# A change to a kernel

A Trainium2 kernel in raw Bass. Each change is traced through the code before it is run; then its result is given, and at the end why.

## The inputs

From the reference program:

~~~python
kernel_name = 'mk_early_fusion_d2_tok_img256_r4_d71518'
~~~

The reference program's inputs, by name, type and shape:

~~~text
x: float32 [16, 3, 128, 128]
txt: float32 [16, 128, 64]
L0_tok_W: float32 [64, 768]
L0_tok_b: float32 [64]
L0_attn_Wq: float32 [512, 64]
L0_attn_Wk: float32 [64, 64]
L0_attn_Wv: float32 [64, 64]
L0_attn_Wo: float32 [64, 512]
L0_ffn_Wg: float32 [64, 8]
L0_ffn_bg: float32 [8]
L0_ffn_W1: float32 [8, 64, 128]
L0_ffn_b1: float32 [8, 128]
L0_ffn_W2: float32 [8, 128, 64]
L0_ffn_b2: float32 [8, 64]
L1_attn_slow_W: float32 [1296, 64]
L1_attn_out_W: float32 [64, 256]
L1_attn_ln_g: float32 [64]
L1_attn_ln_b: float32 [64]
L1_ffn_attention_mask: float32 [8, 1, 1, 1024]
L1_ffn_wr: float32 [64, 1]
L1_ffn_br: float32 [1]
L1_ffn_w1: float32 [64, 256]
L1_ffn_b1: float32 [256]
L1_ffn_w2: float32 [256, 64]
L1_ffn_b2: float32 [64]
~~~

## The kernel

This version passes the check below. Parts that the changes do not touch are left out, as marked.

~~~python
import concourse.bass as bass
from concourse import mybir
from contextlib import ExitStack
F32 = mybir.dt.float32
F32R = mybir.dt.float32r
ALU = mybir.AluOpType
ACT = mybir.ActivationFunctionType
AXL = mybir.AxisListType
IMAGES, CHANNELS, SIDE, PATCH = 16, 3, 128, 16
GRID = SIDE // PATCH
D = 64
SEQ = GRID * GRID + 128
P = 128
TILES = IMAGES * SEQ // P
HEADS = 8
PAIRS = HEADS // 2
EXPERTS, HIDDEN = 8, 128
DH = 32
UNITS = 12
BOTH = 2 * UNITS
ROW = BOTH * DH
FFN_HIDDEN = 256
KEPT = SEQ // 2 - 1
EPS = 1e-5
def token_mixer_kernel(nc, x, txt, tok_W, tok_b, Wq, Wk, Wv, Wo, Wg, bg, W1, b1, W2, b2, slow_W, out_W,
                       ln_g, ln_b, wr, br, w1, fb1, w2, fb2, out):
    ctx = ExitStack()
    with ctx:
        ps = ctx.enter_context(nc.psum_tensor("ps", [P, 8, 512], F32))
        class Place:
            def __init__(self):
                self.stack = ExitStack()
            def __call__(self, name, shape, dtype=F32):
                return self.stack.enter_context(nc.sbuf_tensor(name, shape, dtype))
# ... lines 35 to 99 left out
        beats = moe("beats", [P, TILES, EXPERTS, EXPERTS])[:, :, :, :]
        hid = [moe(f"hid{i}", [P, 512])[:, :] for i in range(4)]
        ysel = [moe(f"ysel{i}", [P, EXPERTS, D])[:, :, :] for i in range(2)]
        ysum = moe("ysum", [P, D])[:, :]
        moe.stack.close()
        early.stack.close()
        fast = Place()
        KK = fast("keys", [P, IMAGES, ROW])[:, :, :]
        UU = fast("values", [P, IMAGES, ROW])[:, :, :]
        prod = fast("prod", [P, IMAGES, ROW])[:, :, :]
        GRAM_ROWS = [prod[:, 3 * i:3 * i + 3, :] for i in range(2)]
        SUM_ROWS = [prod[:, 6 + 2 * i:8 + 2 * i, :] for i in range(3)]
        COEF_ROWS = prod[:, 12:16, :]
        o_tok = prod[:, 0:2, :].rearrange("p a r -> p (a r)").rearrange("p (t d) -> p t d", d=D)
        xT = fast("xT", [D, TILES * P])
        QE = fast("QE", [P, UNITS, 2, DH])
        relu_qk = fast("relu_qk", [P, UNITS, 2 * DH])
        exp_qk = fast("exp_qk", [P, UNITS, 2 * DH])
        beta = [fast(f"beta{i}", [P, UNITS, 2]) for i in range(2)]
        top = fast("top", [P, UNITS])
        rk_top = fast("rk_top", [P, UNITS])
        ksum = fast("ksum", [P, BOTH])
        qsum = fast("qsum", [P, BOTH])
        hs = [fast(f"hs{i}", [P, UNITS, DH]) for i in range(2)]
        hsT = fast("hsT", [P, 2, SEQ])
        fast.stack.close()
        late = Place()
        xTH3 = late("xTH3", [P, TILES * P], F32R)
# ... lines 128 to 141 left out
        def sem(name):
            return ctx.enter_context(nc.semaphore(name))
# ... lines 144 to 150 left out
        vec = sem("vec")
        var_ready, std_ready = sem("var_ready"), sem("std_ready")
        norm_ready = sem("norm_ready")
        tr_ready, tr_evac_a, tr_evac_v = sem("tr_ready"), sem("tr_evac_a"), sem("tr_evac_v")
        qp_ready, qp_evac, score_ready, max_ready, exp_done, wos_ready, g_ready, g_evac, mix_ready, mix_used = (
            sem(n) for n in ("qp_ready", "qp_evac", "score_ready", "max_ready", "exp_done", "wos_ready", "g_ready",
                             "g_evac", "mix_ready", "mix_used"))
        rinv_set, q_high, v_ready, v_evac = (sem(n) for n in ("rinv_set", "q_high", "v_ready", "v_evac"))
        gate_ready, mask_ready, maskT_ready, maskT_evac, bias_ready, bias_used = (
            sem(n) for n in ("gate_ready", "mask_ready", "maskT_ready", "maskT_evac", "bias_ready", "bias_used"))
        up_ready, gelu_done, down_done, y_used, y_vec = (
            sem(n) for n in ("up_ready", "gelu_done", "down_done", "y_used", "y_vec"))
        proj_ready, raw_ready, rk_in, rk_exp, pre_used, hs_ready, soft_in, soft_exp, hsT_ready, hsT_evac, mixo_ready, mixo_used = (
            sem(n) for n in ("proj_ready", "raw_ready", "rk_in", "rk_exp", "pre_used", "hs_ready", "soft_in",
                             "soft_exp", "hsT_ready", "hsT_evac", "mixo_ready", "mixo_used"))
        keys_ready, gram_prod, gram_used, prod_ready, summed, u_sum, u_evac = (
            sem(n) for n in ("keys_ready", "gram_prod", "gram_used", "prod_ready", "summed", "u_sum", "u_evac"))
        wcol_ready, rank_vec, fup_ready, fgelu_done, fdown_ready, fy_vec, out_ready, stored = (
            sem(n) for n in ("wcol_ready", "rank_vec", "fup_ready", "fgelu_done", "fdown_ready", "fy_vec",
                             "out_ready", "stored"))
        fy_free = sem("fy_free")
        def wait(eng, s, value):
            if not (isinstance(value, int) and value <= 0):
                eng.wait_ge(s, value)
        def in_range(s):
            return not isinstance(s, int) or 0 <= s < IMAGES
        def attention_loop(eng, step):
            for s in range(4):
                step(s, s % 2, s // 2)
            with eng.Fori(2, IMAGES // 2 - 1) as q:
                for e in range(2):
                    step(q * 2 + e, e, q)
            for s in range(IMAGES - 2, IMAGES + 2):
                step(s, s % 2, s // 2)
        class Steps:
            def __init__(self, eng, s):
                self.eng, self.s, self.base, self.n = eng, s, 0, 0
            def then(self, ins):
                ins.then_inc(self.s, 1)
                self.n += 1
                self.eng.wait_ge(self.s, self.base + self.n)
        SLOW_BANKS = (0, 1, 4)
        SCALE = float(D // HEADS) ** -0.5
        def chunk(n):
            return (2 * (n // 3) - n % 3) % 3
        def columns(n, half):
            hd, r = 2 * (n // 3) + half, (n % 3 + half) % 3
            return (8 * r + hd - chunk(n)) // 3
        FEATURES = 5 * DH + 2
        units = ps[:, 0:2, 0:3 * FEATURES].rearrange("p b (s f) -> p b s f", s=3)
        gram = ps[:, 2, 0:IMAGES * BOTH].rearrange("p (t r) -> p t r", r=BOTH)
        coef = ps[:, 3, 0:IMAGES * BOTH].rearrange("p (t r) -> p t r", r=BOTH)
        HALF_ROW = ROW // 2
        U_BANK, HS_BANK, OUT_BANK = 4, 6, 7
        def bs(a, i):
            return a[:, 6 * i:6 * i + 6, :].rearrange("p (b s) f -> p b s f", s=3)
        def sum_chunks(n):
            return (n + 1) // 2
        def gram_chunks(n):
            return (n + 2) // 3
        def sums_before(t, reading):
            n = sum(sum_chunks(i) + sum_chunks(i + 1) for i in range(t))
            return n + sum_chunks(t) if reading else n
        def grams_before(t):
            return sum(gram_chunks(i) for i in range(1, t))
        def f32(a):
            return a.bitcast(F32)
        block = ctx.enter_context(nc.Block())
        @block.sync
        def _(sp):
            sp.dma_start(tokW_raw[:, :], tok_W).then_inc(ld_tok, 16)
            pix_v = pixels[:, :].rearrange("p (n i w) -> p n i w", n=IMAGES, i=GRID)
            for n in range(IMAGES):
                for k in range(CHANNELS):
                    sp.dma_start(pix_v[PATCH * k:PATCH * k + PATCH, n, :, :], x[n, k, :, :].rearrange("(i y) w -> y i w", y=PATCH))\
# ... lines 226 to 240 left out
        def _(pool):
            pool.memset(ident[:, :], 0.0).then_inc(ident_set, 1)
            pool.wait_ge(ident_set, 1)
            pool.affine_select(out=ident[:, :], in_=ident[:, :], compare_op=ALU.not_equal, fill=1.0, base=0,
                               pattern=[[-1, P]], channel_multiplier=1).then_inc(ident_set, 1)
            for c in range(8):
                pool.dma_start(b2rep[8 * c:8 * c + 8, :], b2).then_inc(ld_rep, 16)
            for dst, src in ((bg_sb, bg), (tokb_sb, tok_b), (g_sb, ln_g), (b_sb, ln_b), (br_sb, br), (fb2_sb, fb2)):
                pool.dma_start(dst[:, :], src.partition_broadcast(P)).then_inc(ld_bias, 16)
            pool.wait_ge(ld_rep, 8 * 16)
            pool.tensor_copy(b2blk[:, :, :], b2rep[:, :].unsqueeze(1).to_broadcast([D, 8, D])).then_inc(b2_set, 1)
            pool.wait_ge(b2_set, 1)
            pool.affine_select(out=b2blk[:, :, :], in_=b2blk[:, :, :], compare_op=ALU.is_ge, fill=0.0, base=0,
                               pattern=[[-8, 8], [0, D]], channel_multiplier=1).then_inc(b2_set, 1)
            pool.wait_ge(b2_set, 2)
            pool.affine_select(out=b2blk[:, :, :], in_=b2blk[:, :, :], compare_op=ALU.is_ge, fill=0.0, base=7,
                               pattern=[[8, 8], [0, D]], channel_multiplier=-1).then_inc(b2_set, 1)
            for t in range(1, IMAGES):
                pool.wait_ge(keys_ready, t + 1)
                for c in range(gram_chunks(t)):
                    m, n = grams_before(t) + c, min(3, t - 3 * c)
                    wait(pool, gram_used, m - 1)
                    pool.tensor_tensor(GRAM_ROWS[m % 2][:, 0:n, :], KK[:, 3 * c:3 * c + n, :],
                                       KK[:, t, :].unsqueeze(1).to_broadcast([P, n, ROW]), ALU.mult).then_inc(gram_prod, 1)
            pool.wait_ge(norm_ready, 4)
            masks = Steps(pool, masks_set)
            masks.then(pool.memset(earlier[:, :, :], 1.0))
            for rows_, k, base in ((slice(0, P), 0, 0), (slice(0, D), 1, P), (slice(D, P), 1, 0), (slice(0, P), 2, D)):
                m = earlier[rows_, k, :]
                masks.then(pool.affine_select(out=m, in_=m, compare_op=ALU.is_gt, fill=0.0, base=base,
                                              pattern=[[-1, SEQ]], channel_multiplier=1))
        @block.scalar
        def _(act):
# ... lines 274 to 311 left out
            def std(k):
                act.wait_ge(var_ready, k + 1)
                act.activation(stat[:, 1, :], stat[:, 1, :], ACT.Sqrt).then_inc(std_ready, 1)
            def split_xT(k, high):
                for c in range(6):
                    act.wait_ge(tr_ready, 6 * k + c + 1)
                    act.activation(high[:, 512 * c:512 * c + 512], ps[:, c, :], ACT.Copy).then_inc(tr_evac_a, 1)
            std(0)
            split_xT(0, xTH)
            def q_halves(b, e):
                wait(act, score_ready, b * 6 - 6)
                for i in range(PAIRS):
                    act.wait_ge(qp_ready, b * 4 + (i + 1))
                    act.activation(Qs[e][:, 3 * i:3 * i + 3, :, :].rearrange("p r h u -> p h r u"),
                                   ps[:, i % 2, 0:2 * SEQ].rearrange("p (h r u) -> p h r u", h=2, r=3), ACT.Copy)\
                       .then_inc(q_high, 1)
            def exps(b, e):
                wait(act, g_ready, b - 1)
                wait(act, wos_ready, b - 1)
                for m in range(6):
                    act.wait_ge(max_ready, b * 6 + m + 1)
                    for s in range(2):
                        n = 2 * m + s
                        act.activation(probs[e][:, n, :], ps[:, 2 + m % 3, SEQ * s:SEQ * s + SEQ], ACT.Exp,
                                       bias=negmax[e][:, n:n + 1], accum_out=rowsum[e][:, n:n + 1]).then_inc(exp_done, 1)
            def evacuate_g(b, e):
                act.wait_ge(g_ready, b + 1)
                wait(act, mix_ready, b - 1)
                act.activation(Glo[e][:, :, :], ps[:, 6, 0:SEQ], ACT.Copy).then_inc(g_evac, 1)
                act.activation(Ghi[e][:, :, :], ps[0:D, 6, SEQ:2 * SEQ], ACT.Copy).then_inc(g_evac, 1)
            def attention_step(s, e, q):
                if in_range(s + 1):
                    q_halves(s + 1, 1 - e)
                if in_range(s):
                    exps(s, e)
                if in_range(s - 1):
                    evacuate_g(s - 1, 1 - e)
# ... lines 349 to 355 left out
            with act.Fori(0, 6) as ch:
                for e in range(EXPERTS):
                    act.wait_ge(up_ready, ch * 8 + e + 1)
                    act.wait_ge(down_done, ch * 8 + (e - 2 if e >= 4 else 1))
                    act.activation(hid[e % 4], ps[:, e % 2, :], ACT.Gelu, bias=b1T[:, e:e + 1]).then_inc(gelu_done, 1)
            std(2)
# ... lines 362 to 365 left out
            def pre(t):
                kt = KK[:, t, :].rearrange("p (u c d) -> p u c d", c=2, d=DH)[:, :, 1, :]
                ut = UU[:, t, :].rearrange("p (u f) -> p u f", f=2 * DH)
                for i in range(2):
                    act.wait_ge(proj_ready, 2 * t + i + 1)
                    act.activation(bs(kt, i), units[:, :, :, 64:96], ACT.Copy).then_inc(raw_ready, 1)
                    act.activation(bs(ut, i), units[:, :, :, 96:160], ACT.Copy).then_inc(raw_ready, 1)
                    wait(act, pre_used, t)
                    act.activation(bs(relu_qk[:, :, :], i), units[:, :, :, 0:64], ACT.Relu).then_inc(raw_ready, 1)
                    act.activation(bs(exp_qk[:, :, :], i), units[:, :, :, 0:64], ACT.Exp).then_inc(raw_ready, 1)
                    act.activation(bs(beta[t % 2][:, :, :], i), units[:, :, :, 160:162], ACT.Exp, scale=-1.0).then_inc(raw_ready, 1)
            def rk_softmax(t):
                act.wait_ge(rk_in, t + 1)
                kt = KK[:, t, :].rearrange("p (u c d) -> p u c d", c=2, d=DH)[:, :, 1, :]
                act.activation(kt, kt, ACT.Exp).then_inc(rk_exp, 1)
            def transposed_state(t):
                act.wait_ge(hsT_ready, t + 1)
                wait(act, mixo_ready, t)
                act.activation(hsT[:, :, 0:P], ps[:, OUT_BANK, 0:2 * P].rearrange("p (c n) -> p c n", c=2), ACT.Copy)\
                   .then_inc(hsT_evac, 1)
                act.activation(hsT[:, :, P:SEQ], ps[:, OUT_BANK, 2 * P:3 * P].rearrange("p (c n) -> p c n", c=2), ACT.Copy)\
                   .then_inc(hsT_evac, 1)
            pre(0)
            rk_softmax(0)
            pre(1)
            for t in range(IMAGES):
                if t:
                    act.wait_ge(soft_in, t)
                    act.activation(QE[:, :, 1, :], QE[:, :, 1, :], ACT.Exp).then_inc(soft_exp, 1)
                if t + 1 < IMAGES:
                    rk_softmax(t + 1)
                if t:
                    act.wait_ge(u_sum, t)
                    act.activation(UU[:, t, :].rearrange("p (b r) -> p b r", b=2), ps[:, U_BANK:U_BANK + 2, 0:HALF_ROW],
                                   ACT.Copy).then_inc(u_evac, 1)
                    transposed_state(t - 1)
                if t + 2 < IMAGES:
                    pre(t + 2)
                act.wait_ge(summed, sums_before(t + 1, False))
                wait(act, hsT_ready, t - 1)
                act.activation(hs[t % 2][:, :, :], ps[:, HS_BANK, 0:HALF_ROW].rearrange("p (u d) -> p u d", d=DH), ACT.Copy)\
                   .then_inc(hs_ready, 1)
# ... lines 408 to 419 left out
        def _(pe):
            def mm(o, lhsT, rhs, start=True, stop=True):
                return pe.matmul(o, lhsT, rhs, start=start, stop=stop)
            def tr(o, in_):
                k = in_.shape[0]
                return pe.transpose(o, in_, ident[0:k, 0:k])
            def mm_split(o, lhsT, high, low):
                mm(o, lhsT, high, stop=False)
                return mm(o, lhsT, low, start=False)
# ... lines 429 to 467 left out
            def transpose_x(k, src, rows_):
                pe.wait_ge(norm_ready, k + 1)
                for t in range(TILES):
                    last = tr(ps[0:rows_, t // 4, P * (t % 4):P * (t % 4) + P], src[:, t])
                    if t % 4 == 3:
                        last.then_inc(tr_ready, 1)
            transpose_x(0, xn, P)
            pe.wait_ge(tr_evac_v, 6)
            def queries(b, e):
                high, low = (x_[:, bass.ds(b * SEQ, SEQ)].rearrange("c (u r) -> c r u", r=3) for x_ in (xTH, xTL))
                for i in range(PAIRS):
                    wait(pe, qp_evac, b * 4 + (i - 1))
                    mm_split(ps[:, i % 2, 0:SEQ], Nh[:, 2 * i, :], high, low)
                    mm_split(ps[:, i % 2, SEQ:SEQ + P], Nh[:, 2 * i + 1, :], high[:, 1:3, :], low[:, 1:3, :])
                    mm_split(ps[:, i % 2, SEQ + P:2 * SEQ], Nh[:, 2 * i + 1, :], high[:, 0:1, :], low[:, 0:1, :]).then_inc(qp_ready, 1)
            def scores(b, e):
                high, low = (x_[:, bass.ds(b * SEQ, SEQ)].rearrange("c (o j) -> c j o", j=3) for x_ in (xTH, xTL))
                for m in range(6):
                    pe.wait_ge(qp_evac, b * 4 + ((2 * m + 1) // 3 + 1))
                    wait(pe, exp_done, b * 12 + (2 * m - 4))
                    for s in range(2):
                        last = mm_split(ps[:, 2 + m % 3, SEQ * s:SEQ * s + SEQ], Qs[e][:, 2 * m + s, :, :], high, low)
                    last.then_inc(score_ready, 1)
            def values(b):
                wait(pe, v_evac, b * 3)
                mm_split(ps[:, 5, 0:SEQ], WvT[:, :], xTH[:, bass.ds(b * SEQ, SEQ)], xTL[:, bass.ds(b * SEQ, SEQ)]).then_inc(v_ready, 1)
            def mix(b, e):
                pe.wait_ge(g_evac, b * 2 + 2)
                pe.wait_ge(v_evac, b * 3 + 3)
                wait(pe, mix_used, b * 2)
                mm(ps[:, 7, 0:SEQ], Vlo[e][:, :, :], Glo[e][:, :, :], stop=False)
                mm(ps[:, 7, 0:SEQ], Vhi[e][:, :, :], Ghi[e][:, :, :], start=False).then_inc(mix_ready, 1)
            def weigh(b, e):
                wait(pe, g_evac, b * 2)
                pe.wait_ge(wos_ready, b + 1)
                for j in range(3):
                    for m_, c0, c1 in ((P, 0, P), (D, P, SEQ)):
                        for i in range(PAIRS):
                            o = ps[0:m_, 6, (SEQ if c0 else 0) + D * j:(SEQ if c0 else 0) + D * j + D]
                            n = 3 * i + (2 * i - j) % 3
                            last = mm(o, probs[e][:, n, c0:c1], WoS[e][:, n, :], start=(i == 0),
                                      stop=(i == PAIRS - 1))
                last.then_inc(g_ready, 1)
            def attention_step(s, e, q):
                if in_range(s + 1):
                    queries(s + 1, 1 - e)
                if in_range(s):
                    scores(s, e)
                if in_range(s - 1):
                    values(s - 1)
                if in_range(s - 2):
                    mix(s - 2, e)
                if in_range(s - 1):
                    weigh(s - 1, 1 - e)
# ... lines 522 to 539 left out
            def up(ch, e):
                mm_split(ps[:, e % 2, :], W1s[:, e, :], xTH[:, bass.ds(ch * 512, 512)], xTL[:, bass.ds(ch * 512, 512)])\
                    .then_inc(up_ready, 1)
            def down(ch, e):
                pe.wait_ge(gelu_done, ch * 8 + (e + 1))
                if e == 0:
                    pe.wait_ge(y_used, ch * 4 + 1)
                for s in range(4):
                    last = mm(ps[:, 2 + s, D * e:D * e + D], hid[e % 4][:, P * s:P * s + P], W2_sb[:, e, :])
                last.then_inc(down_done, 1)
            def experts(ch, more):
                for e in range(EXPERTS):
                    down(ch, e)
                    if e + 2 < EXPERTS:
                        up(ch, e + 2)
                    elif more:
                        up(ch + 1, e + 2 - EXPERTS)
# ... lines 557 to 565 left out
            def project(t):
                wait(pe, raw_ready, 10 * t)
                here, there = xT[:, SEQ * t:SEQ * t + P], xT[:, SEQ * t + P:SEQ * t + SEQ]
                for b in range(2):
# ... lines 570 to 578 left out
            def sum_update(t):
                wait(pe, u_evac, t - 1)
                for c in range(sum_chunks(t)):
                    m = sums_before(t, False) + c
                    pe.wait_ge(prod_ready, m + 1)
                    for i in range(min(2, t - 2 * c)):
                        for half in range(2):
                            last = mm(ps[:, U_BANK + half, 0:HALF_ROW], ident[:, :],
                                      SUM_ROWS[m % 3][:, i, HALF_ROW * half:HALF_ROW * half + HALF_ROW],
                                      start=(c == 0 and i == 0), stop=False)
                    last.then_inc(summed, 1)
                for half in range(2):
                    last = mm(ps[:, U_BANK + half, 0:HALF_ROW], ident[:, :],
                              UU[:, t, HALF_ROW * half:HALF_ROW * half + HALF_ROW], start=False)
                last.then_inc(u_sum, 1)
            def sum_reading(t):
                wait(pe, hs_ready, t)
                for c in range(sum_chunks(t + 1)):
                    m = sums_before(t, True) + c
                    pe.wait_ge(prod_ready, m + 1)
                    n = min(2, t + 1 - 2 * c)
                    for i in range(n):
                        row = SUM_ROWS[m % 3][:, i, :].rearrange("p (u c d) -> p c u d", c=2, d=DH)
                        for memory in range(2):
                            last = mm(ps[:, HS_BANK, 0:HALF_ROW], ident[:, :], row[:, memory, :, :],
                                      start=(c == 0 and i == 0 and memory == 0), stop=(2 * c + i == t and memory == 1))
                    last.then_inc(summed, 1)
            def output_rows(t):
                pe.wait_ge(hs_ready, t + 1)
                wait(pe, mixo_used, 2 * t)
                for c in range(3):
                    last = tr(ps[:, OUT_BANK, P * c:P * c + P], hs[t % 2][:, 4 * c:4 * c + 4, :])
# ... lines 611 to 639 left out
            def fup(ch, e):
                for a in range(2):
                    mm_split(ps[:, 2 * e + a, :], fsplit[:, FW1 + P * a:FW1 + P * a + P], xTH3[:, bass.ds(ch * 512, 512)],
                             xTL3[:, bass.ds(ch * 512, 512)]).then_inc(fup_ready, 1)
            def fdown(ch, e, c2):
                pe.wait_ge(fgelu_done, ch * 2 + 2)
                pe.wait_ge(fy_free, c2 * 2 + 1)
                for s in range(4):
                    for a in range(2):
                        last = mm(ps[:, 4 + e, D * s:D * s + D], fhid[e][:, a, P * s:P * s + P], w2_sb[:, a, :],
                                  start=(a == 0), stop=(a == 1))
                last.then_inc(fdown_ready, 1)
# ... lines 652 to 660 left out
        def _(dve):
            st = Steps(dve, vec)
            dve.wait_ge(ld_moe, 9 * 16)
            dve.tensor_copy(fraw[:, FWR:FWR + P], wr_raw[:, :].to_broadcast([P, P])).then_inc(wr_set, 1)
            lo = slice(D, P)
            dve.wait_ge(split_high, 2)
            for c in range(2):
                dve.scalar_tensor_tensor(out=Nh[lo, 4 * c:4 * c + 4, :].rearrange("p h c -> p (h c)"), in0=ps[lo, 4 + c, :],
                                         scalar=SCALE, in1=f32(Nh[lo, 4 * c:4 * c + 4, :].rearrange("p h c -> p (h c)")),
                                         op0=ALU.mult, op1=ALU.subtract).then_inc(split_low, 1)
            dve.wait_ge(split_high, 3)
            dve.wait_ge(wt_evac, 3)
# ... lines 673 to 685 left out
            def spread(a):
                return a.unsqueeze(2).to_broadcast([P, TILES, D])
            def layer_norm(k, src, dst, cen, sq):
                st.then(dve.tensor_reduce(stat[:, 0, :], src, axis=AXL.X, op=ALU.add))
                st.then(dve.tensor_scalar(stat[:, 0, :], stat[:, 0, :], 1.0 / D, None, ALU.mult))
                st.then(dve.tensor_tensor(cen, src, spread(stat[:, 0, :]), ALU.subtract))
                st.then(dve.tensor_tensor(sq, cen, cen, ALU.mult))
                st.then(dve.tensor_reduce(stat[:, 1, :], sq, axis=AXL.X, op=ALU.add))
                dve.tensor_scalar(stat[:, 1, :], stat[:, 1, :], 1.0 / D, EPS, ALU.mult, ALU.add).then_inc(var_ready, 1)
                dve.wait_ge(std_ready, k + 1)
                st.then(dve.reciprocal(stat[:, 0, :], stat[:, 1, :]))
                scale = spread(stat[:, 0, :])
                for i in range(2 if len(dst.shape) == 4 else 1):
                    st.then(dve.tensor_tensor(dst[:, :, i, :] if len(dst.shape) == 4 else dst, cen, scale, ALU.mult))
            def split_xT(k, seen, high, low):
                for c in range(6):
                    dve.wait_ge(tr_evac_a, seen + c + 1)
                    dve.tensor_tensor(low[:, 512 * c:512 * c + 512], ps[:, c, :], f32(high[:, 512 * c:512 * c + 512]),
                                      ALU.subtract).then_inc(tr_evac_v, 1)
# ... lines 705 to 707 left out
            def q_halves(b, e):
                for i in range(PAIRS):
                    dve.wait_ge(q_high, b * 4 + (i + 1))
                    to = Qs[e][lo, 3 * i:3 * i + 3, :, :].rearrange("p r h u -> p h r u")
                    dve.tensor_tensor(to, ps[lo, i % 2, 0:2 * SEQ].rearrange("p (h r u) -> p h r u", h=2, r=3), f32(to),
                                      ALU.subtract).then_inc(qp_evac, 1)
            def maxima(b, e):
                wait(dve, exp_done, b * 12 - 12)
                for m in range(6):
                    dve.wait_ge(score_ready, b * 6 + m + 1)
                    dve.tensor_reduce(negmax[e][:, 2 * m:2 * m + 2],
                                      ps[:, 2 + m % 3, 0:2 * SEQ].rearrange("p (h s) -> p h s", h=2), axis=AXL.X,
                                      op=ALU.max, negate=True).then_inc(max_ready, 1)
            def evacuate_v(b, e):
                dve.wait_ge(v_ready, b + 1)
                wait(dve, mix_ready, b - 1)
                for dst, p0, c in ((Vlo[e][0:D, :, :], 0, 0), (Vlo[e][D:P, :, :], D, 1), (Vhi[e][:, :, :], 0, 2)):
                    dve.tensor_copy(dst, ps[p0:p0 + D, 5, D * c:D * c + D].unsqueeze(1).to_broadcast([D, 2, D])).then_inc(v_evac, 1)
            def scale_weights(b, e):
                dve.wait_ge(exp_done, b * 12 + 12)
                wait(dve, wos_ready, b)
                dve.reciprocal(rinv[:, :], rowsum[e][:, :]).then_inc(rinv_set, 1)
                dve.wait_ge(rinv_set, b + 1)
                wait(dve, g_ready, b - 1)
                dve.tensor_tensor(WoS[e][:, :, :], WoT[:, :, :], rinv[:, :].unsqueeze(2).to_broadcast([P, 12, D]), ALU.mult)\
                   .then_inc(wos_ready, 1)
            def residual(b, q, e):
                dve.wait_ge(mix_ready, b + 1)
                own, other = slice(D * e, D * e + D), slice(D - D * e, P - D * e)
                o = ps[:, 7, 0:SEQ].rearrange("p (j d) -> p j d", j=3)
                a = h[own, bass.ds(q * 3 + e, 2), :]
                dve.tensor_tensor(a, a, o[own, 0:3:2, :], ALU.add).then_inc(mix_used, 1)
                a = h[other, bass.ds(q * 3 + 2 * e, 1), :]
                dve.tensor_tensor(a, a, o[other, 1:2, :], ALU.add).then_inc(mix_used, 1)
            def attention_step(s, e, q):
                if in_range(s + 1):
                    q_halves(s + 1, 1 - e)
                if in_range(s):
                    maxima(s, e)
                if in_range(s - 2):
                    residual(s - 2, q - 1, e)
                if in_range(s - 1):
                    scale_weights(s - 1, 1 - e)
                    evacuate_v(s - 1, 1 - e)
            q_halves(0, 0)
            attention_loop(dve, attention_step)
            dve.wait_ge(mix_used, 2 * IMAGES)
            layer_norm(1, h[:, :, :], xn[:, :, :, :], cen, sq)
            dve.sem_inc(norm_ready, 1)
# ... lines 757 to 761 left out
            for a in range(EXPERTS):
                if a:
                    dve.tensor_tensor(beats[:, :, a, 0:a], gate[:, :, 0:a],
                                      gate[:, :, a:a + 1].to_broadcast([P, TILES, a]), ALU.is_ge).then_inc(vec, 1)
                    st.n += 1
                if a < EXPERTS - 1:
                    dve.tensor_tensor(beats[:, :, a, a + 1:], gate[:, :, a + 1:],
                                      gate[:, :, a:a + 1].to_broadcast([P, TILES, EXPERTS - 1 - a]), ALU.is_gt).then_inc(vec, 1)
                    st.n += 1
            dve.wait_ge(vec, st.n)
            st.then(dve.tensor_reduce(mask[:, :, :], beats, axis=AXL.X, op=ALU.add))
            dve.tensor_scalar(mask[:, :, :], mask[:, :, :], 2.0, None, ALU.is_lt).then_inc(mask_ready, 1)
            dve.wait_ge(mask_ready, 1)
            for c in range(3):
                dve.wait_ge(bias_ready, c + 1)
                a = h[:, 8 * c:8 * c + 8, :]
                dve.tensor_tensor(a, a, ps[:, 2 + c, :].rearrange("p (t d) -> p t d", d=D), ALU.add).then_inc(bias_used, 1)
            dve.wait_ge(bias_used, 3)
            dve.sem_inc(y_used, 1)
# ... lines 781 to 797 left out
            layer_norm(3, x1, o_tok, cen2, sq2)
            st.then(dve.tensor_tensor(o_tok, o_tok, g_sb[:, :].unsqueeze(1).to_broadcast([P, TILES, D]), ALU.mult))
            st.then(dve.tensor_tensor(o_tok, o_tok, b_sb[:, :].unsqueeze(1).to_broadcast([P, TILES, D]), ALU.add))
            dve.sem_inc(norm_ready, 1)
            st.then(dve.tensor_tensor(h[:, :, :], h[:, :, :], x1, ALU.add))
            for c in range(1, 6, 2):
                dve.wait_ge(tr_ready, 12 + c + 1)
                dve.tensor_copy(xT[:, 512 * c:512 * c + 512], ps[0:D, c, :]).then_inc(tr_evac_v, 1)
            dve.wait_ge(tr_evac_v, 12 + 3)
            st.then(dve.memset(QE[:, :, :, :], 1.0))
            def over_time(a, n):
                return a.unsqueeze(1).to_broadcast([P, n, a.shape[1]])
            def over_width(a):
                return a.unsqueeze(3).to_broadcast([P, a.shape[1], BOTH, DH])
            def keys_in(t):
                dve.wait_ge(raw_ready, 10 * t + 6)
                kt = KK[:, t, :].rearrange("p (u c d) -> p u c d", c=2, d=DH)
                ut = UU[:, t, :].rearrange("p (r d) -> p r d", d=DH)
                rk, bt = kt[:, :, 1, :], beta[t % 2]
                st.then(dve.tensor_reduce(rk_top[:, :], rk, axis=AXL.X, op=ALU.max))
                dve.tensor_tensor(rk, rk, rk_top[:, :].unsqueeze(2).to_broadcast([P, UNITS, DH]), ALU.subtract).then_inc(rk_in, 1)
                dve.wait_ge(raw_ready, 10 * t + 10)
                st.then(dve.tensor_scalar(bt[:, :, :], bt[:, :, :], 1.0, None, ALU.add))
                st.then(dve.reciprocal(bt[:, :, :], bt[:, :, :]))
                st.then(dve.tensor_tensor(ut, ut, bt[:, :, :].rearrange("p u c -> p (u c)").unsqueeze(2)
                                          .to_broadcast([P, BOTH, DH]), ALU.mult))
                st.then(dve.scalar_tensor_tensor(out=kt[:, :, 0, :], in0=exp_qk[:, :, DH:2 * DH], scalar=1.0,
                                                 in1=relu_qk[:, :, DH:2 * DH], op0=ALU.min, op1=ALU.add))
            def query(t):
                st.then(dve.scalar_tensor_tensor(out=QE[:, :, 0, :], in0=exp_qk[:, :, 0:DH], scalar=1.0,
                                                 in1=relu_qk[:, :, 0:DH], op0=ALU.min, op1=ALU.add))
                dve.sem_inc(pre_used, 1)
            def keys(t):
                dve.wait_ge(rk_exp, t + 1)
                kt = KK[:, t, :].rearrange("p (r d) -> p r d", d=DH)
                st.then(dve.tensor_reduce(ksum[:, :], kt, axis=AXL.X, op=ALU.add))
                st.then(dve.reciprocal(ksum[:, :], ksum[:, :]))
                dve.tensor_tensor(kt, kt, ksum[:, :].unsqueeze(2).to_broadcast([P, BOTH, DH]), ALU.mult).then_inc(keys_ready, 1)
                dve.wait_ge(keys_ready, t + 1)
            def by_width(a):
                return a.rearrange("p t (r d) -> p t r d", d=DH)
            def gram_sums(t, c):
                m, n = grams_before(t) + c, min(3, t - 3 * c)
                dve.wait_ge(gram_prod, m + 1)
                dve.tensor_reduce(gram[:, 3 * c:3 * c + n, :], by_width(GRAM_ROWS[m % 2][:, 0:n, :]), axis=AXL.X, op=ALU.add)\
                   .then_inc(gram_used, 1)
            def scale_gram(t):
                dve.wait_ge(gram_used, grams_before(t + 1))
                gt = gram[:, 0:t, :]
                st.then(dve.scalar_tensor_tensor(out=gt, in0=gt, scalar=-1.0,
                                                 in1=over_time(beta[t % 2][:, :, :].rearrange("p u c -> p (u c)"), t),
                                                 op0=ALU.mult, op1=ALU.mult))
            def weigh_values(m, first, n, weights):
                wait(dve, summed, m - 2)
                dve.tensor_tensor(by_width(SUM_ROWS[m % 3][:, 0:n, :]), by_width(UU[:, first:first + n, :]),
                                  over_width(weights[:, first:first + n, :]), ALU.mult).then_inc(prod_ready, 1)
            def coef_sums(t, c):
                n = min(4, t + 1 - 4 * c)
                st.then(dve.tensor_tensor(COEF_ROWS[:, 0:n, :], KK[:, 4 * c:4 * c + n, :],
                                          over_time(QE[:, :, :, :].rearrange("p u c d -> p (u c d)"), n), ALU.mult))
                st.then(dve.tensor_reduce(coef[:, 4 * c:4 * c + n, :], by_width(COEF_ROWS[:, 0:n, :]), axis=AXL.X, op=ALU.add))
            def soft(t):
                dve.wait_ge(hs_ready, t + 1)
                st.then(dve.tensor_reduce(top[:, :], hs[t % 2][:, :, :], axis=AXL.X, op=ALU.max))
                dve.tensor_tensor(QE[:, :, 1, :], hs[t % 2][:, :, :], top[:, :].unsqueeze(2).to_broadcast([P, UNITS, DH]),
                                  ALU.subtract).then_inc(soft_in, 1)
            def add_out(t):
                dve.wait_ge(mixo_ready, t + 1)
                q, e = t // 2, t % 2
                if e == 0:
                    parts = ((slice(0, P), 3 * q, 0), (slice(0, D), 3 * q + 1, D))
                else:
                    parts = ((slice(D, P), 3 * q + 1, 0), (slice(0, P), 3 * q + 2, D))
                for s, tile, c in parts:
                    dve.tensor_tensor(h[s, tile, :], h[s, tile, :], ps[s, OUT_BANK, 3 * P + c:3 * P + c + D], ALU.add)\
                       .then_inc(mixo_used, 1)
            keys_in(0)
            query(0)
            keys(0)
            def update_chunk(t, c):
                if c < sum_chunks(t):
                    weigh_values(sums_before(t, False) + c, 2 * c, min(2, t - 2 * c), gram)
            for t in range(IMAGES):
                more = t + 1 < IMAGES
                update_chunk(t, 0)
                update_chunk(t, 1)
                if t:
                    soft(t - 1)
                if more:
                    keys_in(t + 1)
                update_chunk(t, 2)
                if t:
                    dve.wait_ge(soft_exp, t)
                st.then(dve.tensor_reduce(qsum[:, :], QE[:, :, :, :].rearrange("p u c d -> p (u c) d"), axis=AXL.X, op=ALU.add))
                st.then(dve.reciprocal(qsum[:, :], qsum[:, :]))
                if more:
                    keys(t + 1)
                for c in range((t + 4) // 4):
                    coef_sums(t, c)
                    update_chunk(t, 2 * c + 3)
                    update_chunk(t, 2 * c + 4)
                if more:
                    query(t + 1)
                ct = coef[:, 0:t + 1, :]
                st.then(dve.tensor_tensor(ct, ct, over_time(qsum[:, :], t + 1), ALU.mult))
                for c in range(sum_chunks(t + 1)):
                    if 2 * c + 2 > t:
                        wait(dve, u_evac, t)
                    weigh_values(sums_before(t, True) + c, 2 * c, min(2, t + 1 - 2 * c), coef)
                    if more and c < gram_chunks(t + 1):
                        gram_sums(t + 1, c)
                if more:
                    for c in range(sum_chunks(t + 1), gram_chunks(t + 1)):
                        gram_sums(t + 1, c)
                    scale_gram(t + 1)
                if t:
                    add_out(t - 1)
            add_out(IMAGES - 1)
            dve.wait_ge(mixo_used, 2 * IMAGES)
            layer_norm(4, h[:, :, :], xn[:, :, :, :], cen3, sq3)
            dve.sem_inc(norm_ready, 1)
            st.then(dve.tensor_tensor(h[:, :, :], h[:, :, :], x1, ALU.add))
            split_xT(3, 15, xTH3, xTL3)
            for c in range(6):
                dve.wait_ge(wcol_ready, c + 1)
                dve.tensor_scalar(wcols[:, 512 * c:512 * c + 512], ps[:, c, :], br_sb[:, 0:1], None, ALU.add).then_inc(rank_vec, 1)
            dve.wait_ge(rank_vec, 6)
            dve.wait_ge(masks_set, 5)
# ... lines 926 to 943 left out
            with dve.Fori(0, 3) as c2:
                fs.base, fs.n = c2 * 4 + 1, 0
                for e in range(2):
# ... lines 947 to 952 left out
                    a = h[:, bass.ds(ch * 4, 4), :]
                    dve.tensor_tensor(a, a, fy, ALU.add).then_inc(out_ready, 1)
                    dve.wait_ge(out_ready, ch + 1)
_INS = ['x', 'txt', 'L0_tok_W', 'L0_tok_b', 'L0_attn_Wq', 'L0_attn_Wk', 'L0_attn_Wv', 'L0_attn_Wo', 'L0_ffn_Wg',
        'L0_ffn_bg', 'L0_ffn_W1', 'L0_ffn_b1', 'L0_ffn_W2', 'L0_ffn_b2', 'L1_attn_slow_W', 'L1_attn_out_W',
        'L1_attn_ln_g', 'L1_attn_ln_b', 'L1_ffn_wr', 'L1_ffn_br', 'L1_ffn_w1', 'L1_ffn_b1', 'L1_ffn_w2', 'L1_ffn_b2']
def kernel(**inputs):
# ... lines 960 to 965 left out
    for name in _INS:
        a = _np.ascontiguousarray(inputs[name])
        arrays[f"in_{name}_dram"] = a
        args.append(nc.dram_tensor(f"in_{name}_dram", a.shape, _mybir.dt.from_np(a.dtype), kind="ExternalInput").ap())
    result = nc.dram_tensor("out_0_dram", (IMAGES, SEQ, D), F32, kind="ExternalOutput").ap()
# ... lines 971 to 974 left out
~~~

## The check

Each version is built for the chip and then run in the instruction-level simulator with its race detector on. The run must end, and the outputs must be finite and agree with the reference within bounds. A version can fail by a data race, a semaphore race, a deadlock, NaN or inf, wrong values, a read of memory that it has not written, or a refusal by the build. The simulator fills memory that was never written with NaN and refuses most reads of bytes that still belong to an earlier tile.

## Change 1, to the kernel above

~~~diff
--- before.py
+++ after.py
@@ -106,13 +106,15 @@
         fast = Place()
         KK = fast("keys", [P, IMAGES, ROW])[:, :, :]
         UU = fast("values", [P, IMAGES, ROW])[:, :, :]
-        prod = fast("prod", [P, IMAGES, ROW])[:, :, :]
+        prod = fast("prod", [P, 18, ROW])[:, :, :]
         GRAM_ROWS = [prod[:, 3 * i:3 * i + 3, :] for i in range(2)]
         SUM_ROWS = [prod[:, 6 + 2 * i:8 + 2 * i, :] for i in range(3)]
-        COEF_ROWS = prod[:, 12:16, :]
+        COEF1_ROWS = [prod[:, 12 + 2 * i:14 + 2 * i, :].rearrange("p a (b s) -> p (a b) s", b=2) for i in range(2)]
+        COEF2_ROWS = prod[:, 16:18, :].rearrange("p a (b s) -> p (a b) s", b=2)
         o_tok = prod[:, 0:2, :].rearrange("p a r -> p (a r)").rearrange("p (t d) -> p t d", d=D)
         xT = fast("xT", [D, TILES * P])
-        QE = fast("QE", [P, UNITS, 2, DH])
+        QE1 = [fast(f"QE1_{i}", [P, UNITS, DH]) for i in range(2)]
+        QE2 = fast("QE2", [P, UNITS, DH])
         relu_qk = fast("relu_qk", [P, UNITS, 2 * DH])
         exp_qk = fast("exp_qk", [P, UNITS, 2 * DH])
         beta = [fast(f"beta{i}", [P, UNITS, 2]) for i in range(2)]
@@ -163,6 +165,8 @@
         proj_ready, raw_ready, rk_in, rk_exp, pre_used, hs_ready, soft_in, soft_exp, hsT_ready, hsT_evac, mixo_ready, mixo_used = (
             sem(n) for n in ("proj_ready", "raw_ready", "rk_in", "rk_exp", "pre_used", "hs_ready", "soft_in",
                              "soft_exp", "hsT_ready", "hsT_evac", "mixo_ready", "mixo_used"))
+        coef_prod, coef_used, query_ready, beta_ready, values_ready, ksum_ready = (
+            sem(n) for n in ("coef_prod", "coef_used", "query_ready", "beta_ready", "values_ready", "ksum_ready"))
         keys_ready, gram_prod, gram_used, prod_ready, summed, u_sum, u_evac = (
             sem(n) for n in ("keys_ready", "gram_prod", "gram_used", "prod_ready", "summed", "u_sum", "u_evac"))
         wcol_ready, rank_vec, fup_ready, fgelu_done, fdown_ready, fy_vec, out_ready, stored = (
@@ -211,6 +215,10 @@
         def sums_before(t, reading):
             n = sum(sum_chunks(i) + sum_chunks(i + 1) for i in range(t))
             return n + sum_chunks(t) if reading else n
+        def coef_chunks(n):
+            return (n + 3) // 4
+        def coefs_before(t):
+            return sum(coef_chunks(i + 1) for i in range(t))
         def grams_before(t):
             return sum(gram_chunks(i) for i in range(1, t))
         def f32(a):
@@ -255,13 +263,45 @@
             pool.wait_ge(b2_set, 2)
             pool.affine_select(out=b2blk[:, :, :], in_=b2blk[:, :, :], compare_op=ALU.is_ge, fill=0.0, base=7,
                                pattern=[[8, 8], [0, D]], channel_multiplier=-1).then_inc(b2_set, 1)
-            for t in range(1, IMAGES):
+            def by_unit(a, n):
+                return a.unsqueeze(1).to_broadcast([P, n, a.shape[1]])
+            def values_and_keys(t):
+                pool.wait_ge(beta_ready, t + 1)
+                ut = UU[:, t, :].rearrange("p (r d) -> p r d", d=DH)
+                pool.tensor_tensor(ut, ut, beta[t % 2][:, :, :].rearrange("p u c -> p (u c)").unsqueeze(2)
+                                   .to_broadcast([P, BOTH, DH]), ALU.mult).then_inc(values_ready, 1)
+                pool.wait_ge(ksum_ready, t + 1)
+                kt = KK[:, t, :].rearrange("p (r d) -> p r d", d=DH)
+                pool.tensor_tensor(kt, kt, ksum[:, :].unsqueeze(2).to_broadcast([P, BOTH, DH]), ALU.mult).then_inc(keys_ready, 1)
                 pool.wait_ge(keys_ready, t + 1)
-                for c in range(gram_chunks(t)):
-                    m, n = grams_before(t) + c, min(3, t - 3 * c)
-                    wait(pool, gram_used, m - 1)
-                    pool.tensor_tensor(GRAM_ROWS[m % 2][:, 0:n, :], KK[:, 3 * c:3 * c + n, :],
-                                       KK[:, t, :].unsqueeze(1).to_broadcast([P, n, ROW]), ALU.mult).then_inc(gram_prod, 1)
+            def gram_products(t, c):
+                m, n = grams_before(t) + c, min(3, t - 3 * c)
+                wait(pool, gram_used, m - 1)
+                pool.tensor_tensor(GRAM_ROWS[m % 2][:, 0:n, :], KK[:, 3 * c:3 * c + n, :],
+                                   by_unit(KK[:, t, :], n), ALU.mult).then_inc(gram_prod, 1)
+            def coef_products(t, c):
+                m, n = coefs_before(t) + c, min(4, t + 1 - 4 * c)
+                pool.wait_ge(query_ready, t + 1)
+                wait(pool, coef_used, m - 1)
+                for i in range(n):
+                    to = COEF1_ROWS[m % 2][:, i, :].rearrange("p (u d) -> p u d", d=DH)
+                    ins = pool.tensor_tensor(to, KK[:, 4 * c + i, :].rearrange("p (u c d) -> p c u d", c=2, d=DH)[:, 0, :, :],
+                                             QE1[t % 2][:, :, :], ALU.mult)
+                ins.then_inc(coef_prod, 1)
+            values_and_keys(0)
+            coef_products(0, 0)
+            for t in range(IMAGES):
+                grams = gram_chunks(t + 1) if t + 1 < IMAGES else 0
+                if t + 1 < IMAGES:
+                    values_and_keys(t + 1)
+                for c in range(2, max(coef_chunks(t + 1), grams + 2)):
+                    if c - 2 < grams:
+                        gram_products(t + 1, c - 2)
+                    if c < coef_chunks(t + 1):
+                        coef_products(t, c)
+                if t + 1 < IMAGES:
+                    for c in range(min(2, coef_chunks(t + 2))):
+                        coef_products(t + 1, c)
             pool.wait_ge(norm_ready, 4)
             masks = Steps(pool, masks_set)
             masks.then(pool.memset(earlier[:, :, :], 1.0))
@@ -373,6 +413,7 @@
                     wait(act, pre_used, t)
                     act.activation(bs(relu_qk[:, :, :], i), units[:, :, :, 0:64], ACT.Relu).then_inc(raw_ready, 1)
                     act.activation(bs(exp_qk[:, :, :], i), units[:, :, :, 0:64], ACT.Exp).then_inc(raw_ready, 1)
+                    wait(act, values_ready, t - 1)
                     act.activation(bs(beta[t % 2][:, :, :], i), units[:, :, :, 160:162], ACT.Exp, scale=-1.0).then_inc(raw_ready, 1)
             def rk_softmax(t):
                 act.wait_ge(rk_in, t + 1)
@@ -391,7 +432,7 @@
             for t in range(IMAGES):
                 if t:
                     act.wait_ge(soft_in, t)
-                    act.activation(QE[:, :, 1, :], QE[:, :, 1, :], ACT.Exp).then_inc(soft_exp, 1)
+                    act.activation(QE2[:, :, :], QE2[:, :, :], ACT.Exp).then_inc(soft_exp, 1)
                 if t + 1 < IMAGES:
                     rk_softmax(t + 1)
                 if t:
@@ -587,6 +628,7 @@
                                       SUM_ROWS[m % 3][:, i, HALF_ROW * half:HALF_ROW * half + HALF_ROW],
                                       start=(c == 0 and i == 0), stop=False)
                     last.then_inc(summed, 1)
+                pe.wait_ge(values_ready, t + 1)
                 for half in range(2):
                     last = mm(ps[:, U_BANK + half, 0:HALF_ROW], ident[:, :],
                               UU[:, t, HALF_ROW * half:HALF_ROW * half + HALF_ROW], start=False)
@@ -804,7 +846,7 @@
                 dve.wait_ge(tr_ready, 12 + c + 1)
                 dve.tensor_copy(xT[:, 512 * c:512 * c + 512], ps[0:D, c, :]).then_inc(tr_evac_v, 1)
             dve.wait_ge(tr_evac_v, 12 + 3)
-            st.then(dve.memset(QE[:, :, :, :], 1.0))
+            st.then(dve.memset(QE2[:, :, :], 1.0))
             def over_time(a, n):
                 return a.unsqueeze(1).to_broadcast([P, n, a.shape[1]])
             def over_width(a):
@@ -812,28 +854,26 @@
             def keys_in(t):
                 dve.wait_ge(raw_ready, 10 * t + 6)
                 kt = KK[:, t, :].rearrange("p (u c d) -> p u c d", c=2, d=DH)
-                ut = UU[:, t, :].rearrange("p (r d) -> p r d", d=DH)
                 rk, bt = kt[:, :, 1, :], beta[t % 2]
                 st.then(dve.tensor_reduce(rk_top[:, :], rk, axis=AXL.X, op=ALU.max))
                 dve.tensor_tensor(rk, rk, rk_top[:, :].unsqueeze(2).to_broadcast([P, UNITS, DH]), ALU.subtract).then_inc(rk_in, 1)
                 dve.wait_ge(raw_ready, 10 * t + 10)
                 st.then(dve.tensor_scalar(bt[:, :, :], bt[:, :, :], 1.0, None, ALU.add))
-                st.then(dve.reciprocal(bt[:, :, :], bt[:, :, :]))
-                st.then(dve.tensor_tensor(ut, ut, bt[:, :, :].rearrange("p u c -> p (u c)").unsqueeze(2)
-                                          .to_broadcast([P, BOTH, DH]), ALU.mult))
+                dve.reciprocal(bt[:, :, :], bt[:, :, :]).then_inc(beta_ready, 1)
                 st.then(dve.scalar_tensor_tensor(out=kt[:, :, 0, :], in0=exp_qk[:, :, DH:2 * DH], scalar=1.0,
                                                  in1=relu_qk[:, :, DH:2 * DH], op0=ALU.min, op1=ALU.add))
             def query(t):
-                st.then(dve.scalar_tensor_tensor(out=QE[:, :, 0, :], in0=exp_qk[:, :, 0:DH], scalar=1.0,
-                                                 in1=relu_qk[:, :, 0:DH], op0=ALU.min, op1=ALU.add))
+                wait(dve, coef_prod, coefs_before(t - 1))
+                dve.scalar_tensor_tensor(out=QE1[t % 2][:, :, :], in0=exp_qk[:, :, 0:DH], scalar=1.0,
+                                         in1=relu_qk[:, :, 0:DH], op0=ALU.min, op1=ALU.add).then_inc(query_ready, 1)
+                dve.wait_ge(query_ready, t + 1)
                 dve.sem_inc(pre_used, 1)
             def keys(t):
                 dve.wait_ge(rk_exp, t + 1)
+                wait(dve, keys_ready, t)
                 kt = KK[:, t, :].rearrange("p (r d) -> p r d", d=DH)
                 st.then(dve.tensor_reduce(ksum[:, :], kt, axis=AXL.X, op=ALU.add))
-                st.then(dve.reciprocal(ksum[:, :], ksum[:, :]))
-                dve.tensor_tensor(kt, kt, ksum[:, :].unsqueeze(2).to_broadcast([P, BOTH, DH]), ALU.mult).then_inc(keys_ready, 1)
-                dve.wait_ge(keys_ready, t + 1)
+                dve.reciprocal(ksum[:, :], ksum[:, :]).then_inc(ksum_ready, 1)
             def by_width(a):
                 return a.rearrange("p t (r d) -> p t r d", d=DH)
             def gram_sums(t, c):
@@ -852,14 +892,20 @@
                 dve.tensor_tensor(by_width(SUM_ROWS[m % 3][:, 0:n, :]), by_width(UU[:, first:first + n, :]),
                                   over_width(weights[:, first:first + n, :]), ALU.mult).then_inc(prod_ready, 1)
             def coef_sums(t, c):
-                n = min(4, t + 1 - 4 * c)
-                st.then(dve.tensor_tensor(COEF_ROWS[:, 0:n, :], KK[:, 4 * c:4 * c + n, :],
-                                          over_time(QE[:, :, :, :].rearrange("p u c d -> p (u c d)"), n), ALU.mult))
-                st.then(dve.tensor_reduce(coef[:, 4 * c:4 * c + n, :], by_width(COEF_ROWS[:, 0:n, :]), axis=AXL.X, op=ALU.add))
+                m, n = coefs_before(t) + c, min(4, t + 1 - 4 * c)
+                dve.wait_ge(keys_ready, t + 1)
+                k4 = KK[:, 4 * c:4 * c + n, :].rearrange("p t (u c d) -> p t c u d", c=2, d=DH)
+                q4 = QE2[:, :, :].unsqueeze(1).to_broadcast([P, n, UNITS, DH])
+                st.then(dve.tensor_tensor(COEF2_ROWS[:, 0:n, :].rearrange("p t (u d) -> p t u d", d=DH), k4[:, :, 1, :, :], q4, ALU.mult))
+                c4 = coef[:, 4 * c:4 * c + n, :].rearrange("p t (u c) -> p t c u", c=2)
+                st.then(dve.tensor_reduce(c4[:, :, 1, :], by_width(COEF2_ROWS[:, 0:n, :]), axis=AXL.X, op=ALU.add))
+                dve.wait_ge(coef_prod, m + 1)
+                dve.tensor_reduce(c4[:, :, 0, :], by_width(COEF1_ROWS[m % 2][:, 0:n, :]), axis=AXL.X, op=ALU.add)\
+                   .then_inc(coef_used, 1)
             def soft(t):
                 dve.wait_ge(hs_ready, t + 1)
                 st.then(dve.tensor_reduce(top[:, :], hs[t % 2][:, :, :], axis=AXL.X, op=ALU.max))
-                dve.tensor_tensor(QE[:, :, 1, :], hs[t % 2][:, :, :], top[:, :].unsqueeze(2).to_broadcast([P, UNITS, DH]),
+                dve.tensor_tensor(QE2[:, :, :], hs[t % 2][:, :, :], top[:, :].unsqueeze(2).to_broadcast([P, UNITS, DH]),
                                   ALU.subtract).then_inc(soft_in, 1)
             def add_out(t):
                 dve.wait_ge(mixo_ready, t + 1)
@@ -885,10 +931,14 @@
                     soft(t - 1)
                 if more:
                     keys_in(t + 1)
+                    query(t + 1)
                 update_chunk(t, 2)
                 if t:
                     dve.wait_ge(soft_exp, t)
-                st.then(dve.tensor_reduce(qsum[:, :], QE[:, :, :, :].rearrange("p u c d -> p (u c) d"), axis=AXL.X, op=ALU.add))
+                for memory, query_ in enumerate((QE1[t % 2], QE2)):
+                    dve.tensor_reduce(qsum[:, memory:BOTH:2], query_[:, :, :], axis=AXL.X, op=ALU.add).then_inc(vec, 1)
+                    st.n += 1
+                dve.wait_ge(vec, st.n)
                 st.then(dve.reciprocal(qsum[:, :], qsum[:, :]))
                 if more:
                     keys(t + 1)
@@ -896,13 +946,13 @@
                     coef_sums(t, c)
                     update_chunk(t, 2 * c + 3)
                     update_chunk(t, 2 * c + 4)
-                if more:
-                    query(t + 1)
+                dve.wait_ge(coef_used, coefs_before(t + 1))
                 ct = coef[:, 0:t + 1, :]
                 st.then(dve.tensor_tensor(ct, ct, over_time(qsum[:, :], t + 1), ALU.mult))
                 for c in range(sum_chunks(t + 1)):
                     if 2 * c + 2 > t:
                         wait(dve, u_evac, t)
+                        wait(dve, values_ready, t + 1)
                     weigh_values(sums_before(t, True) + c, 2 * c, min(2, t + 1 - 2 * c), coef)
                     if more and c < gram_chunks(t + 1):
                         gram_sums(t + 1, c)
~~~

### Trace

1. Hunks in order.
- `prod` goes from 16 to 18 rows. `COEF_ROWS` becomes two `COEF1_ROWS` (rows 12:14 and 14:16) plus `COEF2_ROWS` (16:18).
- `QE` becomes `QE1[0..1]` and `QE2`.
- Six semaphores and the helpers `coef_chunks`, `coefs_before` are added.
- Pool now scales UU and KK, forms gram products, and forms coefficient products of memory 0.
- ACT waits `values_ready` before writing beta, and its Exp uses `QE2`.
- PE waits `values_ready` before reading UU[t].
- DVE: memset of `QE2`; `keys_in`, `query`, `keys`, `coef_sums` and `soft` are rewritten; `query(t+1)` moves forward; qsum is made by two strided reduces; waits on `coef_used` and `values_ready` are added.

2. Does it fit? `prod` grows by 2*768*4 = 6144 bytes and the query buffers go from 3072 to 4608, so 7680 bytes more. The printed fast place is KK 49152 + UU 49152 + prod 55296 + xT 12288 + queries 4608 + relu/exp 6144 + small 480 + hs 3072 + hsT 1536 = 181728 bytes. The Trainium skill's SBUF page leaves about 208 KiB (212992) usable. The persistent tiles are left out, so the full total cannot be formed; some risk stays here.

3. Shapes. A `COEF1_ROWS` entry is [P,2,768] viewed as [P,4,384]. The row `i` view is [P,12,32], matching `[:, 0, :, :]` of KK's "p c u d" view and `QE1`. `k4[:, :, 1, :, :]` is [P,n,12,32], equal to `q4` and the destination. `c4[:, :, 0, :]` is [P,n,12] with step 2, fp32 in PSUM, written by DVE. `qsum[:, memory:BOTH:2]` holds 12 elements in the same u,c order as coef. Pool touches SBUF only. Layouts agree.

4. Who writes UU[t] before each reader? ACT raw writes are covered by DVE's `raw_ready` wait 10t+10, then `beta_ready`. Pool waits t+1, multiplies, and increments `values_ready`. PE waits `values_ready >= t+1` before the UU matmul, and ACT's overwrite follows `u_sum`. DVE reads row t first in the chunk with `2 * c + 2 > t`, behind `u_evac` t and `values_ready` t+1. At t=0 the only chunk has 2>0, so it waits for value 1. Later reads of older rows come after those waits. This path is ordered.

5. Keys and ksum. DVE `keys(t)` waits `rk_exp`, reduces KK[t] with a wait, then takes the reciprocal into `ksum_ready`. Pool waits t+1, scales, and waits its own `keys_ready`. Could DVE overwrite ksum under Pool? `wait(dve, keys_ready, t)` needs scaling of t-1 finished. `coef_sums` waits `keys_ready` t+1 before reading KK. Nothing is left open.

6. Beta slots. ACT `pre(t)` reuses slot t%2 after `values_ready >= t-1`, meaning Pool finished image t-2. DVE's other reader is `scale_gram(t-2)`, in trip t-3 with a wait. ACT has also waited `pre_used` t, raised by `query(t-1)` in trip t-2, later than that. The moved `query` therefore still covers it. Does `scale_gram(t+1)` read beta after an unwaited reciprocal? `gram_sums` first waits `gram_prod`, and Pool raised that only after waiting `beta_ready`. Ordered through Pool.

7. QE1 slots. `query(t+1)` waits `coef_prod >= coefs_before(t)`, covering every product of t-1, which used the same slot. DVE's own qsum read of t-1 was waited by `dve.wait_ge(vec, st.n)`. For t=0 and 1 the counts are 0 and the wait is skipped. After the write, `query_ready` is waited before `pre_used`, so exp_qk and relu_qk are free when ACT rewrites them. `keys_in`'s last reading of them ended earlier through `st.then`.

8. Coefficient products: `ins.then_inc(coef_prod, 1)` sits only on the last of up to four Pool instructions. May an earlier row be unfinished when it fires? The skill's TensorE page says GPSIMD is per-Q7 strict FIFO, and its GPSIMD page that completion of an instruction needs all eight cores; every core's earlier rows are then written. How the race detector models this is not printed, but the order holds on the chip. Buffer reuse: chunk m waits `coef_used >= m-1`, so chunk m-2 has been reduced.

9. Counter order by hand. coefs_before gives 0,1,2,3,4,6,... Pool issues coef(0,0), VK(1), gram(1,0), coef(1,0), and so on. At t=12, coef_chunks(13)=4 and grams=gram_chunks(13)=5, so the range is 2..6: gram0, coef2, gram1, coef3, gram2, gram3, gram4, then coef(13,0) and coef(13,1). Indices rise one by one for both. At t=15 grams is 0 and only coef 2 and 3 are issued. DVE consumes coef 0..3 in the same order, then grams.

10. Deadlock? In trip 12, DVE finishes all four coef sums before the first gram sum. Pool gets past gram0 and gram1 with all old grams consumed, and coef3 comes before gram2, the first that needs gram0 used. coef2 needs coef0 used, which DVE supplies without grams of 13. `VK(t+1)` waits `ksum_ready` from `keys(t+1)`; DVE before that point needs only `keys_ready` t+1, made in Pool's previous trip, `coef_prod` of t-1, and ACT's `soft_exp` and `rk_exp`. ACT's `pre(t+2)` wait for `values_ready` t+1 is likewise old. PE's `values_ready` t+1 comes from trip t-1, before sum_update(t) could finish its product chunks. No cycle is found.

11. First trip: DVE raises `beta_ready`, `query_ready`, `ksum_ready` to 1. keys_in(1) and query(1) proceed, and keys(1) waits `keys_ready` 1 from Pool. coef_sums(0,0) waits `coef_prod` 1, issued before Pool blocks on ksum of 1. It runs.

12. Remaining DVE hazards. `COEF2_ROWS` is used by DVE alone with both instructions waited. Row 0 of coef is waited by `coef_used` coefs_before(t+1) before the qsum scaling. `QE2` is rewritten after the previous waited reads; its memset is waited and gives the finite softmax of zeros at t=0 as before. The changed two-input operations start on partition 0. Banks 2 and 3 stay with DVE. Each new semaphore is raised by a single engine.

13. End of the fast place. Late tiles may reuse Pool's bytes; DVE has waited the final `coef_used`, with Pool's last gram consumed in trip 14. Pool's mask work still follows `norm_ready` 4. Lines of `kernel`, `output_rows` and `project` are partly left out, and nothing rests on them.

14. Weighing. The riskiest new access is Pool's QE1/KK product against DVE's rewrite and reduction, closed by `wait(dve, coef_prod, coefs_before(t - 1))` and `dve.wait_ge(coef_prod, m + 1)`. The leftovers are the unformed space total and the single increment per product group. The forecast is a pass.

Verdict before the run: it passes the check (chance of passing: 82 in 100).

### Result

The version passed the check.

## Why change 1 passed

A near version failed with a data race:

~~~text
RaceCondition: Single-core race (core 0)
WRITE(beta0) without proper synchronization with prior op READ(beta0) which is Pool instruction #25, but this WRITE is only synchronized with Pool instructions through #24.
Prior Instruction I-163 :  PL TensorTensor wait:S[beta_ready]>=1 out=[dt.float32@values_set:[[12288, 128], [1, 768]]] in=[dt.float32@values_set:[[12288, 128], [1, 768]], dt.float32@beta0_set:[[24, 128], [1, 24], [0, 32]]] op=AluOpType.mult  update:S[values_ready]++1
[cut]
~~~

From that version to this one:

~~~diff
--- before.py
+++ after.py
@@ -414,4 +414,5 @@
                     act.activation(bs(relu_qk[:, :, :], i), units[:, :, :, 0:64], ACT.Relu).then_inc(raw_ready, 1)
                     act.activation(bs(exp_qk[:, :, :], i), units[:, :, :, 0:64], ACT.Exp).then_inc(raw_ready, 1)
+                    wait(act, values_ready, t - 1)
                     act.activation(bs(beta[t % 2][:, :, :], i), units[:, :, :, 160:162], ACT.Exp, scale=-1.0).then_inc(raw_ready, 1)
             def rk_softmax(t):
@@ -952,4 +953,5 @@
                     if 2 * c + 2 > t:
                         wait(dve, u_evac, t)
+                        wait(dve, values_ready, t + 1)
                     weigh_values(sums_before(t, True) + c, 2 * c, min(2, t + 1 - 2 * c), coef)
                     if more and c < gram_chunks(t + 1):
~~~

The easiest place to break was the reuse of `beta[t % 2]`. Before the change, DVE itself read beta to scale UU and waited on that product through `st.then`, before `query` raised `pre_used`. ACT's `wait(act, pre_used, t)` therefore covered the read.

The change moves the product to Pool, and for image 0 `pre_used` now says nothing about it. In trip 0, DVE runs `keys_in(1)` and `query(1)`, which raises `pre_used` to 2 with no wait on Pool's work for image 0. ACT's `pre(2)` could then write beta0 while Pool still reads it.

`wait(act, values_ready, t - 1)` closes this. For t = 2 it needs `values_ready` at 1, which Pool raises when the image 0 product completes. In general it covers image t-2, the last user of the slot. DVE's `scale_gram(t-2)` read is still covered by `pre_used`.

The near version lacks that wait. It also lacks DVE's `wait(dve, values_ready, t + 1)`, but in trip 0 that line stands after `query(1)` has raised `pre_used`, so it does not order ACT's write through `pre_used`. The message names a WRITE(beta0) against Pool #25, I-163, the multiply of `values_set` by `beta0_set` that waits for `beta_ready`>=1 and raises `values_ready`. The writer's own line is cut. In the printed code the first write of beta0 after that read is ACT's Exp in `pre(2)`; DVE's writes in `keys_in(2)` wait for `raw_ready` at 30, which ACT reaches only after it, so the added ACT wait orders them too. The rule that a write must be synchronised with the prior read comes from the message. The pass is a simulator result; a chip was not run.

The trace in hindsight. The forecast was right. Step 6 decided it: it took slot t%2, the value `values_ready >= t-1` and image t-2, and separately covered `scale_gram(t-2)` through `pre_used`.

Step 10 is false where it says DVE before `keys(t+1)` "needs only `keys_ready` t+1", `coef_prod` of t-1, `soft_exp` and `rk_exp`. The printed code also waits there on `summed` in `weigh_values`, `hs_ready` in `soft` and `raw_ready` in `keys_in`. No hang followed.

Step 14 ranks the QE1 product as riskiest, while the near run broke on beta, which step 6 had closed. The pass settles the open space total from step 2 and, for the detector, the single increment per product group in step 8.

To carry over. When a read moves from one engine to another, recheck every semaphore by which the buffer's next writer was held back, and find the first reuse trip where the old semaphore no longer implies that the moved read has completed.
